# A change to a kernel

A Trainium2 kernel in Tile for eight cores. Each change is traced through the code before it is run; then its result is given, and at the end why.

## The inputs

From the reference program:

~~~python
kernel_name = 'mk_adj_resnorm_d4_adj_128_351ec7'
~~~

The reference program's inputs, by name, type and shape, before any split over the cores:

~~~text
x: bfloat16 [4096, 128]
adj: bfloat16 [4096, 4096]
L0_gnn_W: bfloat16 [128, 128]
L0_gnn_a: bfloat16 [256, 1]
L1_gnn_W0: bfloat16 [3, 128, 256]
L1_gnn_b0: bfloat16 [256]
L1_gnn_W1: bfloat16 [3, 256, 128]
L1_gnn_b1: bfloat16 [128]
L2_gnn_weight: bfloat16 [128, 128]
L2_gnn_att_src: bfloat16 [1, 4, 32]
L2_gnn_att_dst: bfloat16 [1, 4, 32]
L2_gnn_bias: bfloat16 [128]
L3_gnn_W_self: bfloat16 [128, 128]
L3_gnn_W_neigh: bfloat16 [128, 128]
~~~

## The kernel

This version passes the check below.

~~~python
import concourse.bass as bass
import concourse.tile as tile
from concourse import mybir
from concourse.masks import make_identity
from contextlib import ExitStack
A = mybir.AluOpType
AF = mybir.ActivationFunctionType
AX = mybir.AxisListType
BF = mybir.dt.bfloat16
F32 = mybir.dt.float32
I32 = mybir.dt.int32
RG = [list(range(8))]
EPS = 1e-5
SAFE = 60.0
ET = mybir.EngineType
def input_shard_spec():
    return {}
def l2_plan():
    order = []
    for k in range(16):
        order += [(k // 8 * 2, k % 8), (k // 8 * 2 + 1, k % 8)]
    TG, TA, TT, TP = 1.05, 2.83, 1.135, 4.0
    dve = act = pool = 0.0
    act_q = [c for c in order if c[0] % 2 == 1]
    dve_q = [c for c in order if c[0] % 2 == 0]
    act_q, extra = act_q[:-1], act_q[-1:]
    dve_q += extra
    ev = []
    ready = []
    act_t = 0.0
    for c in act_q:
        act_t += TA
        ready.append((act_t, c))
        ev.append((act_t - TA, "GA", c))
        ev.append((act_t, "den", c, "a"))
    left = 32
    pend = []
    while left:
        due = [r for r in ready if r[0] <= dve]
        if pend:
            c, g = pend.pop(0)
            if pool <= dve and left > 3:
                st = max(pool, dve)
                pool = st + TP
                ev.append((st, "TP", c))
                ev.append((pool, "num", c, g))
            else:
                ev.append((dve, "TD", c))
                dve += TT
                ev.append((dve, "num", c, g))
            left -= 1
        elif due:
            t, c = due[0]
            ready.remove(due[0])
            pend.append((c, "a"))
        elif dve_q:
            c = dve_q.pop(0)
            ev.append((dve, "GD", c))
            dve += TG
            ev.append((dve, "den", c, "d"))
            pend.append((c, "d"))
        else:
            dve = min(r[0] for r in ready)
    ev = sorted(ev, key=lambda e: e[0])
    return ev
def kernel(tc, ins, outs):
    nc = tc.nc
    x, adj = ins["x"], ins["adj"]
    out = outs[0]
    def sync_dep(later, earlier):
        tc.add_manual_dep(later.ins if hasattr(later, "ins") else later, (earlier.ins if hasattr(earlier, "ins") else earlier).name,
                          mybir.DependencyInfo(mybir.DependencyClass.Sync, mybir.DependencyReason.DATA), reason="order")
    es = ExitStack()
    with es:
        man = es.enter_context(ExitStack())
        man.enter_context(tc.manual_schedule())
        const = es.enter_context(tc.sbuf_pool(name="const", bufs=1))
        big = es.enter_context(tc.sbuf_pool(name="big", bufs=1))
        wk = es.enter_context(tc.sbuf_pool(name="wk", bufs=3))
        ps = es.enter_context(tc.psum_pool(name="ps", bufs=1))
        ePx = tc.sbuf_pool(name="early", bufs=1, reuse_waits="tile")
        eP = ePx.__enter__()
        def mm(name):
            return ps.tile([128, 512], F32, name=name, tag="mm", bufs=8)
        def tp(name):
            return ps.tile([128, 1024], BF, name=name, tag="mm", bufs=8)
        W = const.tile([128, 128], BF, name="W")
        a2 = const.tile([128, 2], BF, name="a2")
        nc.scalar.dma_start(out=W[:], in_=ins["L0_gnn_W"][:, :])
        nc.scalar.dma_start(out=a2[:], in_=ins["L0_gnn_a"][:, :].rearrange("(k p) o -> p (k o)", p=128))
        pid = nc.sync.partition_id()
        base = pid * 512
        xo = eP.tile([128, 4, 128], BF, name="xo")
        nc.sync.dma_start(out=xo[:], in_=x[bass.ds(base, 512), :].rearrange("(p b) f -> p b f", b=4))
        adjT = big.tile([128, 32, 512], BF, name="adjT")
        posT = big.tile([128, 32, 512], BF, name="posT")
        adjC = big.tile([128, 32, 512], BF, name="adjC")
        A2 = posT
        adjrow_v = adj[bass.ds(base, 512), :].rearrange("(p b) j -> p b j", b=4)
        rows = [adjC[:, 4 * i:4 * i + 4, :].rearrange("p c f -> p (c f)") for i in range(8)]
        def load_row(i):
            return nc.sync.dma_start(out=rows[i], in_=adjrow_v[:, i // 2, (i % 2) * 2048:(i % 2 + 1) * 2048])
        for i in range(3):
            load_row(i)
        ident = const.tile([128, 128], BF, name="ident")
        make_identity(nc, ident[:])
        nc.scalar.preload_act_table_set("natural_log_exp_and_others")
        evU = const.tile([128, 8, 4, 4], BF, name="evU")
        miU = const.tile([128, 4, 4], BF, name="miU")
        PW0 = 134
        PW2 = 284
        NE = 32 * PW0
        exA32 = const.tile([128, 16 * PW2], F32, name="exA")
        exA = exA32[:].bitcast(BF)
        exB = const.tile([128, NE], BF, name="exB")
        ex = [t.rearrange("p (r b f) -> p r b f", r=8, b=4) for t in (exA[:, 0:NE], exB[:], exA[:, NE:2 * NE])]
        ev2 = exA.rearrange("p (r b f) -> p r b f", r=8, b=4)
        ev2f = exA32[:].rearrange("p (r b f) -> p r b f", r=8, b=4)
        mi = [const.tile([128, 4, PW0], BF, name=f"mi{i}") for i in range(3)]
        miPf = const.tile([128, 4, PW2 // 2], F32, name="miP")
        mi2 = miPf[:].bitcast(BF)
        W2N = [144, 284, 144, 284]
        NS = 1 + 4 * 8
        cctx = tc.collective(replica_groups=RG, shared_outs=[evU[:], exA32[:], exB[:]], sems=NS)
        cc = cctx.__enter__()
        sem_i = [0]
        def send(dst, src, acq, pat="R p f -> S p R f"):
            s = cc.sems[sem_i[0]]
            sem_i[0] += 1
            inc = cc.remote_dma_broadcast_einops(dst, src, remote_sem=s, repeat=pat)
            cc.wait_inc(s, inc, acquire=[acq])
        tW = tp("tW")
        nc.tensor.transpose(tW[:, 0:128], W[:], ident[:])
        WT = eP.tile([128, 128], BF, name="WT")
        nc.vector.tensor_copy(WT[:], tW[:, 0:128])
        pWa = mm("pWa")
        nc.tensor.matmul(pWa[:, 0:2], WT[:], a2[:], start=True, stop=True)
        wahl = const.tile([128, 4], BF, name="wahl")
        nc.vector.tensor_copy(wahl[:, 0:2], pWa[:, 0:2])
        nc.vector.tensor_tensor(wahl[:, 2:4], pWa[:, 0:2], wahl[:, 0:2], A.subtract)
        tX = tp("tX")
        for b in range(4):
            nc.tensor.transpose(tX[:, b * 128:(b + 1) * 128], xo[:, b, :], ident[:])
        xT = eP.tile([128, 4, 128], BF, name="xT")
        nc.vector.tensor_copy(xT[:].rearrange("p b f -> p (b f)"), tX[:, 0:512])
        pU = mm("pU")
        for b in range(4):
            nc.tensor.matmul(pU[:, b * 4:b * 4 + 4], xT[:, b, :], wahl[:], start=True, stop=True)
        u32 = const.tile([128, 4, 2], F32, name="u32")
        nc.vector.tensor_reduce(u32[:], pU[:, 0:16].rearrange("p (b k t) -> p b t k", b=4, k=2), AX.X, A.add)
        posU = eP.tile([128, 32, 5], BF, name="posU")
        negU = eP.tile([128, 32, 5], BF, name="negU")
        nc.gpsimd.memset(posU[:], 0.0)
        nc.gpsimd.memset(negU[:], 1.0)
        miUv = miU[:].rearrange("p b (t k) -> p b t k", t=2)
        nc.vector.tensor_copy(miUv[:, :, :, 0], u32[:])
        lastU = nc.vector.tensor_tensor(miUv[:, :, :, 1], u32[:], miUv[:, :, :, 0], A.subtract)
        send(evU[:], miU[:], evU[:], "R p b f -> S p R b f")
        sync_dep(load_row(3), lastU)
        for i in range(4, 8):
            load_row(i)
        ones_row = const.tile([1, 256], BF, name="ones_row")
        nc.vector.memset(ones_row[:], 1.0)
        ones_col = const.tile([128, 1], BF, name="ones_col")
        nc.vector.memset(ones_col[:], 1.0)
        epst = const.tile([128, 1], F32, name="epst")
        nc.vector.memset(epst[:], EPS)
        def cload(name, shape, ap, eng=nc.sync):
            t = const.tile(shape, BF, name=name)
            eng.dma_start(out=t[:], in_=ap)
            return t
        W0 = cload("W0", [128, 3, 256], ins["L1_gnn_W0"][:, :, :].rearrange("k f o -> f k o"))
        W1t = const.tile([128, 3, 2, 128], BF, name="W1t")
        nc.sync.dma_start(out=W1t[:].rearrange("p k h o -> p (k h) o"), in_=ins["L1_gnn_W1"][:, :, :].rearrange("k (h p) o -> p (k h) o", p=128))
        W1 = W1t[:].rearrange("p k h o -> p h k o")
        b0r = cload("b0r", [1, 256], ins["L1_gnn_b0"][:].rearrange("(o f) -> o f", o=1))
        b1r = cload("b1r", [1, 128], ins["L1_gnn_b1"][:].rearrange("(o f) -> o f", o=1))
        L2w = cload("L2w", [128, 128], ins["L2_gnn_weight"][:, :])
        ats = cload("ats", [128, 1], ins["L2_gnn_att_src"][:, :, :].rearrange("o h f -> (h f) o"))
        atd = cload("atd", [128, 1], ins["L2_gnn_att_dst"][:, :, :].rearrange("o h f -> (h f) o"))
        bir = cload("bir", [1, 128], ins["L2_gnn_bias"][:].rearrange("(o f) -> o f", o=1))
        Ws = cload("Ws", [128, 128], ins["L3_gnn_W_self"][:, :])
        Wn = cload("Wn", [128, 128], ins["L3_gnn_W_neigh"][:, :])
        negc = const.tile([128, 4], F32, name="negc")
        hw = eP.tile([128, 4, 128], F32, name="hw")
        ngs = {}
        def tr_half(i):
            b, hf = i // 2, i % 2
            bs = slice(b * 128, (b + 1) * 128)
            rv = rows[i].rearrange("p (r q k) -> p r k q", r=4, k=4)
            for q in range(2):
                t = tp("tA")
                c0 = hf * 16 + q * 8
                for k in range(8):
                    c = c0 + k
                    nc.tensor.transpose(t[:, k * 128:(k + 1) * 128], rv[:, c // 4 - 4 * hf, c % 4, :], ident[:])
                dst = adjT[:, c0:c0 + 8, bs]
                src = t[:].rearrange("p (c f) -> p c f", c=8)
                if q == 1 and i in (1, 3, 5, 6, 7):
                    nc.vector.tensor_copy(dst, src)
                else:
                    nc.scalar.copy(dst, src)
            ng = ngp.tile([128, 16, 128], BF, name="ng", bufs=3)
            ngs[i] = ng
            step = 8 if i >= 6 else 16
            for c0 in range(0, 16, step):
                cs = slice(hf * 16 + c0, hf * 16 + c0 + step)
                nc.vector.tensor_scalar(posT[:, cs, bs], adjT[:, cs, bs], 0.0, None, A.is_gt)
                nc.vector.tensor_scalar(ng[:, c0:c0 + step, :], adjT[:, cs, bs], 0.0, None, A.is_lt)
        accL = {}
        ngx = tc.sbuf_pool(name="ngp", bufs=1, reuse_waits="tile")
        ngp = ngx.__enter__()
        def l0a_half(i):
            b, hf = i // 2, i % 2
            bs = slice(b * 128, (b + 1) * 128)
            if hf == 0:
                accL[b] = mm(f"acc{b}")
            acc = accL[b]
            for k in range(16):
                c = hf * 16 + k
                nc.tensor.matmul(acc[:, 0:5], posT[:, c, bs], posU[:, c, :], start=(c == 0), stop=False)
                nc.tensor.matmul(acc[:, 0:5], ngs[i][:, k, :], negU[:, c, :], start=False, stop=(c == 31))
            if hf == 0:
                return
            e2 = wk.tile([128, 2], F32, name="e2")
            nc.vector.tensor_reduce(e2[:], acc[:, 0:4].rearrange("p (t k) -> p t k", k=2), AX.X, A.add)
            e2l = wk.tile([128, 2], F32, name="e2l")
            nc.vector.scalar_tensor_tensor(e2l[:], e2[:], 0.2, e2[:], A.mult, A.max)
            ec = wk.tile([128, 1], F32, name="ec")
            nc.vector.tensor_scalar(ec[:], e2l[:, 0:1], SAFE, -SAFE, A.min, A.max)
            w1 = wk.tile([128, 1], F32, name="w1")
            nc.scalar.activation(w1[:], ec[:], AF.Exp)
            ehl = mi[0][:, b, 130:134].rearrange("p (t k) -> p t k", k=2)
            nc.vector.tensor_copy(ehl[:, :, 0], e2l[:])
            nc.vector.tensor_tensor(ehl[:, :, 1], e2l[:], ehl[:, :, 0], A.subtract)
            nc.vector.tensor_tensor(mi[0][:, b, 129:130], ec[:], e2l[:, 0:1], A.not_equal)
            nc.vector.tensor_scalar(mi[0][:, b, 0:128], hw[:, b, :], w1[:, 0:1], None, A.mult)
            nc.vector.tensor_copy(mi[0][:, b, 128:129], w1[:])
            nc.vector.tensor_copy(negc[:, b:b + 1], acc[:, 4:5])
            send(ex[0][:, :, b, :], mi[0][:, b, :], ex[0][:, :, b, :])
        tr_half(0)
        pH = mm("pH")
        for b in range(4):
            nc.tensor.matmul(pH[:, b * 128:(b + 1) * 128], xT[:, b, :], W[:], start=True, stop=True)
        nc.scalar.copy(hw[:].rearrange("p b f -> p (b f)"), pH[:])
        tr_half(1)
        yx = eP.tile([128, 4, 128], F32, name="yx")
        evUc = evU[:].rearrange("p r b f -> p (r b) f")
        nc.gpsimd.tensor_copy(posU[:, :, 0:4], evUc)
        nc.gpsimd.tensor_copy(negU[:, :, 0:2], evUc[:, :, 2:4])
        nc.gpsimd.tensor_copy(negU[:, :, 2:4], evUc[:, :, 0:2])
        nc.gpsimd.tensor_copy(yx[:], xo[:])
        tr_half(2)
        tr_half(3)
        l0a_half(0)
        l0a_half(1)
        for i in range(4, 8):
            tr_half(i)
            l0a_half(i - 2)
        l0a_half(6)
        l0a_half(7)
        ngx.__exit__(None, None, None)
        def prod(acc, src, width=128, pre=False, after=None, lhs=None, tail=2, flip=True):
            after = after or {}
            def one(b, r, q, st, sp):
                c = 4 * r + q
                a_ = adjT[:, c, b * 128:(b + 1) * 128]
                if flip:
                    return nc.tensor.matmul(acc[b][:, 0:width], a_, src(r, q), start=st, stop=sp)
                return nc.tensor.matmul(acc[b][:, 0:width], src(r, q), a_, start=st, stop=sp)
            first = {}
            for q in range(4 - tail):
                for r in range(8):
                    for b in range(4):
                        m = one(b, r, q, (not pre) and q == 0 and r == 0, False)
                        if r == 0 and b == 0:
                            first[q] = m
                if ("q", q) in after:
                    after["q", q](first[q])
            for b in range(4):
                for q in range(4 - tail, 4):
                    for r in range(8):
                        one(b, r, q, False, q == 3 and r == 7)
                    if (b, q) in after:
                        after[b, q]()
        adjC_v = adj[:, bass.ds(base, 512)].rearrange("(r p b) m -> p r b m", r=8, b=4)
        def load_C(rs_, gate):
            for r in rs_:
                d = nc.sync.dma_start(out=adjC[:, r * 4:(r + 1) * 4, :], in_=adjC_v[:, r, :, :])
                sync_dep(d, gate)
        def square(rs_):
            for r in rs_:
                nc.vector.tensor_tensor(A2[:, r * 4:(r + 1) * 4, :], adjC[:, r * 4:(r + 1) * 4, :], adjC[:, r * 4:(r + 1) * 4, :], A.mult)
        def ln_block(y, dst, mv, rs, b):
            st = wk.tile([128, 6], F32, name="st")
            nc.vector.bn_stats(st[:], y)
            nc.vector.bn_aggr(mv[:, b, :], st[:])
            lnv = wk.tile([128, 1], F32, name="lnv")
            nc.scalar.activation(lnv[:], mv[:, b, 1:2], AF.Ln, bias=epst[:, 0:1])
            nc.scalar.activation(rs[:, b:b + 1], lnv[:], AF.Exp, scale=-0.5)
            return nc.gpsimd.tensor_scalar(dst, y, mv[:, b, 0:1], rs[:, b:b + 1], A.subtract, A.mult)
        def ln_tiles(nm):
            return (const.tile([128, 4, 2], F32, name="mv" + nm), const.tile([128, 4], F32, name="rs" + nm))
        def own_T(src, d, name):
            t = tp("t" + name)
            for b in range(4):
                nc.tensor.transpose(t[:, b * 128:(b + 1) * 128], src(b), ident[:])
            nc.vector.tensor_copy(d[:], t[:, 0:512])
        accs = [mm(f"n0_{b}") for b in range(4)]
        pden = mm("pden")
        rd = const.tile([128, 4], F32, name="rd")
        flg = const.tile([1, 1], I32, name="flg")
        badb = const.tile([128, 1], BF, name="badb")
        y0 = eP.tile([128, 4, 128], F32, name="y0")
        pdv = pden[:, 0:8].rearrange("p (b k) -> p b k", k=2)
        def den_mm(q):
            for r in range(8):
                for b in range(4):
                    c = 4 * r + q
                    nc.tensor.matmul(pden[:, 2 * b:2 * b + 2], posT[:, c, b * 128:(b + 1) * 128], ex[0][:, r, q, 128:130],
                                     start=(q == 0 and r == 0 and b == 0), stop=(q == 3 and r == 7 and b == 3))
        def derived():
            global_["Wd0"] = Wd0 = const.tile([128, 256], BF, name="Wd0")
            nc.vector.tensor_tensor(Wd0[:], W0[:, 0, :], W0[:, 2, :], A.subtract)
            global_["W02"] = W02 = const.tile([128, 256], BF, name="W02")
            nc.vector.tensor_scalar(W02[:], W0[:, 2, :], 2.0, None, A.mult)
            global_["V"] = V = const.tile([128, 2, 3, 128], BF, name="V")
            nc.vector.tensor_scalar(V[:, :, 0, :], W1[:, :, 2, :], 2.0, None, A.mult)
            nc.vector.tensor_copy(V[:, :, 1, :], W1[:, :, 1, :])
            nc.vector.tensor_tensor(V[:, :, 2, :], W1[:, :, 0, :], W1[:, :, 2, :], A.subtract)
            hm = const.tile([128, 4], BF, name="hm")
            nc.vector.tensor_reduce(hm[:], ident[:].rearrange("p (h k) -> p h k", h=4), AX.X, A.max)
            m32 = const.tile([128, 32], BF, name="m32")
            nc.vector.tensor_tensor(m32[:], ident[:, 0:32], ident[:, 32:64], A.add)
            nc.vector.tensor_tensor(m32[:], m32[:], ident[:, 64:96], A.add)
            nc.vector.tensor_tensor(m32[:], m32[:], ident[:, 96:128], A.add)
            global_["m32"] = m32
            asd = const.tile([128, 8], BF, name="asd")
            af = const.tile([128, 2], F32, name="af")
            nc.vector.tensor_copy(af[:, 0:1], ats[:])
            nc.vector.tensor_copy(af[:, 1:2], atd[:])
            nc.vector.tensor_scalar(asd[:, 0:4], hm[:], af[:, 0:1], None, A.mult)
            nc.vector.tensor_scalar(asd[:, 4:8], hm[:], af[:, 1:2], None, A.mult)
            pv = mm("pv")
            nc.tensor.matmul(pv[:, 0:8], L2w[:], asd[:], start=True, stop=True)
            tw = tp("tw")
            nc.tensor.transpose(tw[:, 0:128], L2w[:], ident[:])
            global_["HW2"] = HW2 = const.tile([128, 140], BF, name="HW2")
            nc.vector.tensor_copy(HW2[:, 0:128], tw[:, 0:128])
            for k, m_ in enumerate((-0.8, 1.0, 0.2)):
                nc.vector.tensor_scalar(HW2[:, 128 + 4 * k:132 + 4 * k], pv[:, 0:4], m_, None, A.mult)
            global_["vdb"] = vdb = const.tile([128, 4, 128], BF, name="vdb")
            nc.vector.tensor_copy(vdb[:], pv[:, 4:8].unsqueeze(2).to_broadcast([128, 4, 128]))
            pb = mm("pb")
            nc.tensor.matmul(pb[:, 0:128], ones_row[:, 0:128], bir[:], start=True, stop=True)
            global_["bib"] = bib = const.tile([128, 128], F32, name="bib")
            nc.scalar.copy(bib[:], pb[:, 0:128])
        global_ = {}
        def exact_attention():
            with tc.sbuf_pool(name="fb", bufs=1) as fb:
                scr = posT[:].rearrange("p c f -> p (c f)").bitcast(F32).rearrange("p (t c m) -> p t c m", t=2, c=8)
                S, T1 = scr[:, 0], scr[:, 1]
                P = fb.tile([128, 8, 512], BF, name="P")
                xf = fb.tile([128, 8, 4, 128], BF, name="xf")
                nc.sync.dma_start(out=xf[:], in_=x[:, :].rearrange("(r p b) f -> p r b f", r=8, b=4))
                ee = fb.tile([128, 2, 32], F32, name="ee")
                exv = exA[:, 0:NE].rearrange("p (c f) -> p c f", f=PW0)
                for t in range(2):
                    nc.vector.tensor_tensor(ee[:, t, :], exv[:, :, 130 + 2 * t], exv[:, :, 131 + 2 * t], A.add)
                i32 = fb.tile([128, 128], F32, name="i32")
                nc.vector.tensor_copy(i32[:], ident[:])
                o32 = fb.tile([128, 128], F32, name="o32")
                nc.vector.memset(o32[:], 1.0)
                obf = fb.tile([128, 128], BF, name="obf")
                nc.vector.memset(obf[:], 1.0)
                mx = fb.tile([128, 512], F32, name="mx")
                dg = fb.tile([128, 512], F32, name="dg")
                zT = fb.tile([128, 512], BF, name="zT")
                m4 = fb.tile([128, 4], F32, name="m4")
                pA, pB, pC = mm("fpA"), mm("fpB"), mm("fpC")
                def scores(k):
                    At = adjT[:, 8 * k:8 * k + 8, :]
                    eb = [ee[:, t, 8 * k:8 * k + 8].unsqueeze(2).to_broadcast([128, 8, 512]) for t in range(2)]
                    nc.vector.scalar_tensor_tensor(S, At, 0.0, eb[0], A.is_gt, A.mult)
                    nc.vector.scalar_tensor_tensor(T1, At, 0.0, eb[1], A.is_lt, A.mult)
                    nc.vector.tensor_tensor(S, S, T1, A.add)
                    nc.vector.tensor_scalar(T1, At, 0.0, -9e15, A.is_equal, A.mult)
                    nc.vector.tensor_tensor(S, S, T1, A.add)
                for k in range(4):
                    scores(k)
                    dst = mx if k == 0 else dg
                    nc.vector.tensor_reduce(dst[:], S.rearrange("p c m -> p m c"), AX.X, A.max)
                    if k:
                        nc.vector.tensor_tensor(mx[:], mx[:], dg[:], A.max)
                for b in range(4):
                    nc.tensor.transpose(pA[:, b * 128:(b + 1) * 128], mx[:, b * 128:(b + 1) * 128], i32[:])
                nc.vector.tensor_reduce(m4[:], pA[:].rearrange("p (b j) -> p b j", b=4), AX.X, A.max)
                for b in range(4):
                    nc.vector.tensor_scalar(dg[:, b * 128:(b + 1) * 128], i32[:], m4[:, b:b + 1], None, A.mult)
                nc.tensor.matmul(pA[:], o32[:], dg[:], start=True, stop=True)
                nc.vector.tensor_copy(mx[:], pA[:])
                for k in range(4):
                    scores(k)
                    nc.vector.tensor_tensor(S, S, mx[:].unsqueeze(1).to_broadcast([128, 8, 512]), A.subtract)
                    nc.scalar.activation(P[:], S, AF.Exp)
                    for c in range(8):
                        nc.tensor.matmul(pB[:], obf[:], P[:, c, :], start=(k == 0 and c == 0), stop=(k == 3 and c == 7))
                    nc.vector.tensor_tensor(P[:], P[:], adjT[:, 8 * k:8 * k + 8, :], A.mult)
                    for c in range(8):
                        nc.tensor.matmul(pC[:], xf[:, 2 * k + c // 4, c % 4, :], P[:, c, :], start=(k == 0 and c == 0), stop=(k == 3 and c == 7))
                nc.vector.reciprocal(mx[:], pB[:])
                nc.vector.tensor_tensor(zT[:], pC[:], mx[:], A.mult)
                for b in range(4):
                    nc.tensor.matmul(pA[:, b * 128:(b + 1) * 128], zT[:, b * 128:(b + 1) * 128], W[:], start=True, stop=True)
                nc.vector.tensor_tensor(yx[:].rearrange("p b f -> p (b f)"), yx[:].rearrange("p b f -> p (b f)"), pA[:], A.add)
                nc.vector.memset(rd[:], 0.0)
        def guard():
            bad = wk.tile([128, 4], F32, name="bad")
            nc.vector.tensor_tensor(bad[:], pdv[:, :, 1], negc[:], A.add)
            bad1 = wk.tile([128, 1], F32, name="bad1")
            nc.vector.tensor_reduce(bad1[:], bad[:], AX.X, A.add)
            nc.vector.tensor_copy(badb[:], bad1[:])
            nc.vector.tensor_scalar(rd[:], pdv[:, :, 0], 1e-37, None, A.max)
            nc.vector.reciprocal(rd[:], rd[:])
        def guard2():
            pf = mm("pf")
            nc.tensor.matmul(pf[0:1, 0:1], ones_col[:], badb[:], start=True, stop=True)
            nc.vector.tensor_scalar(flg[:], pf[0:1, 0:1], 0.0, None, A.is_gt)
        def take_guard():
            rv = nc.values_load(flg[0:1, 0:1], min_val=0, max_val=1)
            with tc.If(rv > 0):
                exact_attention()
        def dens(first):
            load_C((0, 1, 2, 3), first)
            derived()
            for q in range(4):
                den_mm(q)
            guard()
        mv0, rs0 = ln_tiles("0")
        x1 = mi[1]
        mark = {}
        def fin0(b):
            nc.vector.scalar_tensor_tensor(y0[:, b, :], accs[b][:, 0:128], rd[:, b:b + 1], yx[:, b, :], A.mult, A.add)
            mark[b] = ln_block(y0[:, b, :], x1[:, b, 0:128], mv0, rs0, b)
            send(ex[1][:, :, b, 0:128], x1[:, b, 0:128], ex[1][:, :, b, 0:128])
        def after_b0():
            take_guard()
            fin0(0)
        prod(accs, lambda r, q: ex[0][:, r, q, 0:128], after={("q", 1): dens, (0, 2): guard2, (0, 3): after_b0,
             (1, 3): lambda: fin0(1), (2, 3): lambda: fin0(2), (3, 3): lambda: fin0(3)})
        Wd0, W02, V, HW2, vdb, bib, m32 = (global_[k] for k in ("Wd0", "W02", "V", "HW2", "vdb", "bib", "m32"))
        x1k = const.tile([128, 4, 128], BF, name="x1k")
        nc.gpsimd.tensor_copy(x1k[:], x1[:, :, 0:128])
        ePx.__exit__(None, None, None)
        l1x = tc.sbuf_pool(name="l1", bufs=1, reuse_waits="tile")
        l1 = l1x.__enter__()
        x1T = l1.tile([128, 512], BF, name="x1T")
        Y1T = l1.tile([128, 512], BF, name="Y1T")
        Y2T = l1.tile([128, 512], BF, name="Y2T")
        hT = l1.tile([128, 2, 512], BF, name="hT")
        accs = [mm(f"n1_{b}") for b in range(4)]
        Y1 = mi[2]
        def fin1(b):
            mark[b] = nc.vector.tensor_copy(Y1[:, b, 0:128], accs[b][:, 0:128])
            send(ex[2][:, :, b, 0:128], Y1[:, b, 0:128], ex[2][:, :, b, 0:128])
        def q1_1(first):
            load_C((4, 5), first)
            own_T(lambda b: x1[:, b, 0:128], x1T, "x1T")
        square((0, 1, 2))
        prod(accs, lambda r, q: ex[1][:, r, q, 0:128], after={("q", 1): q1_1,
             (0, 3): lambda: fin1(0), (1, 3): lambda: fin1(1), (2, 3): lambda: fin1(2), (3, 3): lambda: fin1(3)})
        accs2 = [mm(f"n2_{b}") for b in range(4)]
        phb = [None] * 4
        T2 = mi[0]
        def q1_2(first):
            load_C((6, 7), first)
            own_T(lambda b: Y1[:, b, 0:128], Y1T, "Y1T")
            for b in range(4):
                phb[b] = mm(f"ph{b}")
                bs = slice(b * 128, (b + 1) * 128)
                for h in range(2):
                    hs = slice(h * 128, (h + 1) * 128)
                    o = phb[b][:, hs]
                    nc.tensor.matmul(o, b0r[:, hs], ones_row[:, 0:128], start=(h == 0), stop=False)
                    nc.tensor.matmul(o, Wd0[:, hs], x1T[:, bs], start=False, stop=False)
                    nc.tensor.matmul(o, W0[:, 1, hs], Y1T[:, bs], start=False, stop=False)
        def fin2a(b):
            bs = slice(b * 128, (b + 1) * 128)
            nc.vector.tensor_copy(Y2T[:, bs], accs2[b][:, 0:128])
        def fin2b(b):
            bs = slice(b * 128, (b + 1) * 128)
            pv_ = phb[b][:, 0:256].rearrange("p (h m) -> p h m", h=2)
            for h in range(2):
                nc.tensor.matmul(pv_[:, h, :], W02[:, h * 128:(h + 1) * 128], Y2T[:, bs], start=False, stop=(h == 1))
            E = wk.tile([128, 2, 128], F32, name="E")
            nc.scalar.activation(E[:], pv_, AF.Relu, scale=-1.0)
            nc.scalar.activation(E[:], E[:], AF.Exp, scale=-1.0)
            nc.vector.scalar_tensor_tensor(hT[:, :, bs], E[:], -1.0, pv_, A.add, A.max)
        accs3 = [None] * 4
        def fin2c(b):
            bs = slice(b * 128, (b + 1) * 128)
            pt = mm(f"pt{b}")
            for h in range(2):
                nc.tensor.matmul(pt[:, 0:128], hT[:, h, bs], V[:, h, 0, :], start=(h == 0), stop=(h == 1))
            mark[b] = nc.vector.tensor_copy(T2[:, b, 0:128], pt[:, 0:128])
            send(ex[0][:, :, b, 0:128], T2[:, b, 0:128], ex[0][:, :, b, 0:128])
        def pre(k):
            def f(b):
                accs3[b] = mm(f"n{k}_{b}")
                if k == 4:
                    nc.tensor.matmul(accs3[b][:, 0:128], ones_row[:, 0:128], b1r[:], start=True, stop=False)
                for h in range(2):
                    nc.tensor.matmul(accs3[b][:, 0:128], hT[:, h, b * 128:(b + 1) * 128], V[:, h, k - 2, :], start=(h == 0 and k == 3), stop=False)
            return f
        square((3, 4, 5))
        prod(accs2, lambda r, q: ex[2][:, r, q, 0:128], flip=False, after={("q", 1): q1_2,
             (0, 3): lambda: fin2a(0), (1, 2): lambda: fin2b(0), (1, 3): lambda: fin2a(1), (2, 2): lambda: fin2b(1),
             (2, 3): lambda: fin2a(2), (3, 2): lambda: fin2b(2), (3, 3): lambda: fin2a(3)})
        pre3 = pre(3)
        fin2c(0)
        fin2b(3)
        fin2c(1)
        pre3(0)
        fin2c(2)
        pre3(1)
        fin2c(3)
        pre3(2)
        pre3(3)
        square((6, 7))
        accs = list(accs3)
        Q = mi[1]
        def fin3(b, accs=accs):
            mark[b] = nc.vector.tensor_copy(Q[:, b, 0:128], accs[b][:, 0:128])
            send(ex[1][:, :, b, 0:128], Q[:, b, 0:128], ex[1][:, :, b, 0:128])
        prod(accs, lambda r, q: ex[0][:, r, q, 0:128], pre=True, after={
             (0, 3): lambda: fin3(0), (1, 3): lambda: fin3(1), (2, 3): lambda: fin3(2), (3, 3): lambda: fin3(3)})
        pre4 = pre(4)
        for b in range(4):
            pre4(b)
        accs = list(accs3)
        mv1, rs1 = ln_tiles("1")
        x2 = const.tile([128, 4, 128], BF, name="x2")
        x2T = const.tile([128, 4, 128], BF, name="x2T")
        D = const.tile([128, 4, 512], BF, name="D")
        Dv = D[:].rearrange("p h (m g) -> p g h m", g=4)
        def fin4a(b):
            E4 = wk.tile([128, 128], F32, name="E4")
            nc.scalar.activation(E4[:], accs[b][:, 0:128], AF.Relu, scale=-1.0)
            nc.scalar.activation(E4[:], E4[:], AF.Exp, scale=-1.0)
            y = wk.tile([128, 128], F32, name="y")
            nc.vector.scalar_tensor_tensor(y[:], E4[:], -1.0, accs[b][:, 0:128], A.add, A.max)
            y2 = wk.tile([128, 128], F32, name="y2")
            nc.vector.tensor_tensor(y2[:], y[:], x1k[:, b, :], A.add)
            ln_block(y2[:], x2[:, b, :], mv1, rs1, b)
        def fin4b(b):
            t = tp("tx2")
            nc.tensor.transpose(t[:, 0:128], x2[:, b, :], ident[:])
            nc.vector.tensor_copy(x2T[:, b, :], t[:, 0:128])
        def fin4c(b):
            ph = mm("phs")
            nc.tensor.matmul(ph[:, 0:140], x2T[:, b, :], HW2[:], start=True, stop=True)
            pd = mm("pd")
            for h in range(4):
                nc.tensor.matmul(pd[:, h * 128:(h + 1) * 128], vdb[:, h, :], x2T[:, b, :], start=True, stop=True)
            sc = miPf[:, b, 64:76]
            e12 = wk.tile([128, 12], F32, name="e12")
            nc.scalar.activation(e12[:], ph[:, 128:140], AF.Exp)
            nc.vector.tensor_copy(sc[:, 0:8], e12[:, 0:8])
            nc.vector.tensor_copy(mi2[:, b, 0:128], ph[:, 0:128])
            if W2N[b] > 144:
                nc.vector.tensor_scalar(sc[:, 8:12], e12[:, 8:12], -1.0, None, A.mult)
                nc.vector.tensor_copy(mi2[:, b, 152:156], e12[:, 8:12])
                nc.vector.tensor_tensor(mi2[:, b, 156:284].rearrange("p (h f) -> p h f", h=4), ph[:, 0:128].rearrange("p (h f) -> p h f", h=4),
                                        e12[:, 8:12].unsqueeze(2).to_broadcast([128, 4, 32]), A.mult)
            w_ = W2N[b]
            send(ev2f[:, :, b, 0:w_ // 2], miPf[:, b, 0:w_ // 2], ev2f[:, :, b, 0:w_ // 2])
            nc.scalar.activation(Dv[:, b], pd[:].rearrange("p (h m) -> p h m", h=4), AF.Exp, scale=0.8)
        prod(accs, lambda r, q: ex[1][:, r, q, 0:128], pre=True, after={
             (0, 3): lambda: fin4a(0), (1, 3): lambda: fin4a(1), (2, 3): lambda: (fin4a(2), fin4b(0)), (3, 3): lambda: fin4a(3)})
        fin4c(0)
        for b in range(1, 4):
            fin4b(b)
            fin4c(b)
        x2b = const.tile([128, 4, 128], F32, name="x2b")
        man.close()
        l1x.__exit__(None, None, None)
        l2 = es.enter_context(tc.sbuf_pool(name="l2", bufs=1, reuse_waits="tile"))
        pdn = mm("pdn")
        pnm = mm("pnm")
        pfx = mm("pfx")
        ev = l2_plan()
        pe_ev = [e for e in ev if e[1] in ("den", "num")]
        dens_ = [e for e in pe_ev if e[1] == "den"]
        nums = [e for e in pe_ev if e[1] == "num"]
        fixes = [e for e in dens_ if e[3] == "a"]
        pn_first = [True]
        Gs, Ts = {}, {}
        Gb = [l2.tile([128, 4, 512], BF, name=f"G{i}") for i in range(6)]
        Tb = [l2.tile([128, 4, 512], BF, name=f"T{i}") for i in range(5)]
        with tc.manual_schedule():
            for e in ev:
                q, r = e[2]
                c = 4 * r + q
                sc = ev2f[:, r, q, 64:76]
                if e[1] in ("GA", "GD"):
                    G = Gb[len(Gs) % len(Gb)]
                    Gs[c] = G[:]
                    for h in range(4):
                        if e[1] == "GD":
                            nc.vector.tensor_scalar(G[:, h, :], D[:, h, :], sc[:, h:h + 1], sc[:, 4 + h:5 + h], A.max, A.mult)
                        else:
                            nc.scalar.activation(G[:, h, :], D[:, h, :], AF.Relu, scale=sc[:, 4 + h:5 + h], bias=sc[:, 8 + h:9 + h])
                elif e[1] in ("TD", "TP"):
                    Tt = Tb[len(Ts) % len(Tb)]
                    Ts[c] = Tt
                    (nc.gpsimd if e[1] == "TP" else nc.vector).tensor_tensor(
                        Tt[:], Gs[c], A2[:, c, :].unsqueeze(1).to_broadcast([128, 4, 512]), A.mult)
                elif e[1] == "den":
                    first, last = e is dens_[0], e is dens_[-1]
                    adC = adjC[:, c, :].rearrange("p (m g) -> p g m", g=4)
                    Gv = Gs[c].rearrange("p h (m g) -> p g h m", g=4)
                    for g in range(4):
                        for t in range(4):
                            nc.tensor.matmul(pdn[32 * t:32 * t + 32, g * 128:(g + 1) * 128].rearrange("p (h m) -> p h m", h=4),
                                             adC[:, g, 32 * t:32 * t + 32], Gv[:, g, :, 32 * t:32 * t + 32],
                                             start=(first and g == 0), stop=(last and g == 3), tile_position=(0, 32 * t))
                    if e[3] == "a":
                        A2v = A2[:, c, :].rearrange("p (m g) -> p g m", g=4)
                        for g in range(4):
                            nc.tensor.matmul(pnm[:, g * 128:(g + 1) * 128], A2v[:, g, :], ev2[:, r, q, 156:284], start=pn_first[0], stop=False)
                            pn_first[0] = False
                            nc.tensor.matmul(pfx[:, g * 4:g * 4 + 4], adC[:, g, :], ev2[:, r, q, 152:156],
                                             start=(e is fixes[0] and g == 0), stop=(e is fixes[-1] and g == 3))
                else:
                    last = e is nums[-1]
                    Tv = Ts[c][:].rearrange("p h (m g) -> p g h m", g=4)
                    for g in range(4):
                        for h in range(4):
                            nc.tensor.matmul(pnm[:, g * 128 + h * 32:g * 128 + h * 32 + 32], Tv[:, g, h, :], ev2[:, r, q, h * 32:h * 32 + 32],
                                             start=pn_first[0], stop=(last and g == 3 and h == 3))
                            pn_first[0] = False
        man.enter_context(tc.manual_schedule())
        nc.gpsimd.tensor_tensor(x2b[:], x2[:], bib[:].unsqueeze(1).to_broadcast([128, 4, 128]), A.add)
        mv2, rs2 = ln_tiles("2")
        x3 = const.tile([128, 4, 128], BF, name="x3")
        sx = const.tile([128, 4, 128], F32, name="sx")
        Z = mi[2]
        nc.gpsimd.memset(Z[:, :, 128:129], 1.0)
        for g in range(4):
            dm = wk.tile([128, 4, 32], F32, name="dm")
            nc.vector.tensor_tensor(dm[:], pdn[:, g * 128:(g + 1) * 128].rearrange("p (k m) -> p k m", m=32), m32[:].unsqueeze(1).to_broadcast([128, 4, 32]), A.mult)
            den = wk.tile([128, 4], F32, name="den")
            nc.vector.tensor_reduce(den[:], dm[:], AX.X, A.add)
            nc.vector.tensor_tensor(den[:], den[:], pfx[:, g * 4:g * 4 + 4], A.add)
            nc.vector.reciprocal(den[:], den[:])
            z = wk.tile([128, 128], F32, name="z")
            nc.vector.tensor_tensor(z[:].rearrange("p (h f) -> p h f", h=4), pnm[:, g * 128:(g + 1) * 128].rearrange("p (h f) -> p h f", h=4),
                                    den[:].unsqueeze(2).to_broadcast([128, 4, 32]), A.mult)
            nc.vector.tensor_tensor(z[:], z[:], x2b[:, g, :], A.add)
            ln_block(z[:], x3[:, g, :], mv2, rs2, g)
            t = tp("tx3")
            nc.tensor.transpose(t[:, 0:128], x3[:, g, :], ident[:])
            x3T = wk.tile([128, 128], BF, name="x3T")
            nc.vector.tensor_copy(x3T[:], t[:, 0:128])
            pz = mm("pz")
            nc.tensor.matmul(pz[:, 0:128], x3T[:], Wn[:], start=True, stop=True)
            nc.tensor.matmul(pz[:, 128:256], x3T[:], Ws[:], start=True, stop=True)
            nc.scalar.copy(Z[:, g, 0:128], pz[:, 0:128])
            send(ex[1][:, :, g, 0:129], Z[:, g, 0:129], ex[1][:, :, g, 0:129])
            nc.vector.tensor_tensor(sx[:, g, :], pz[:, 128:256], x3[:, g, :], A.add)
        accs = [mm(f"n5_{b}") for b in range(4)]
        mv3, rs3 = ln_tiles("3")
        O = mi[0]
        ov = out[:, :].rearrange("(r p b) f -> p r b f", r=8, b=4)
        exo = exA[:, 0:32 * 128].rearrange("p (r b f) -> p r b f", r=8, b=4)
        def fin5(b):
            rg = wk.tile([128, 1], F32, name="rg")
            nc.vector.tensor_scalar(rg[:], accs[b][:, 128:129], 1.0, None, A.max)
            nc.vector.reciprocal(rg[:], rg[:])
            y = wk.tile([128, 128], F32, name="y")
            nc.vector.scalar_tensor_tensor(y[:], accs[b][:, 0:128], rg[:, 0:1], sx[:, b, :], A.mult, A.add)
            ln_block(y[:], O[:, b, 0:128], mv3, rs3, b)
            send(exo[:, :, b, :], O[:, b, 0:128], exo[:, :, b, :])
            if b % 2 == 1:
                nc.sync.dma_start(out=ov[:, :, b - 1:b + 1, :], in_=exo[:, :, b - 1:b + 1, :])
        prod(accs, lambda r, q: ex[1][:, r, q, 0:129], width=129, after={
             (0, 3): lambda: fin5(0), (1, 3): lambda: fin5(1), (2, 3): lambda: fin5(2), (3, 3): lambda: fin5(3)})
        cctx.__exit__(None, None, None)
~~~

## The check

Each version is built for the chip and then run in the instruction-level simulator with its race detector on. The run must end, and the outputs must be finite and agree with the reference within bounds. A version can fail by a data race, a semaphore race, a deadlock, NaN or inf, wrong values, a read of memory that it has not written, or a refusal by the build. The simulator fills memory that was never written with NaN and refuses most reads of bytes that still belong to an earlier tile. Tile gives a tile its slot at its first write; tiles of one tag take their slots in the order in which the code first writes them, while other ready work may be reordered; a deadlock over slots is found when the kernel is built.

## Change 1, to the kernel above

~~~diff
--- before.py
+++ after.py
@@ -19,7 +19,7 @@
     order = []
     for k in range(16):
         order += [(k // 8 * 2, k % 8), (k // 8 * 2 + 1, k % 8)]
-    TG, TA, TT, TP = 1.05, 2.83, 1.135, 4.0
+    TG, TA, TT, TP = 1.3, 2.83, 1.135, 4.0
     dve = act = pool = 0.0
     act_q = [c for c in order if c[0] % 2 == 1]
     dve_q = [c for c in order if c[0] % 2 == 0]
@@ -292,13 +292,17 @@
             for r in rs_:
                 nc.vector.tensor_tensor(A2[:, r * 4:(r + 1) * 4, :], adjC[:, r * 4:(r + 1) * 4, :], adjC[:, r * 4:(r + 1) * 4, :], A.mult)
         def ln_block(y, dst, mv, rs, b):
+            ln_stats(y, mv, b)
+            return ln_norm(y, dst, mv, rs, b)
+        def ln_stats(y, mv, b):
             st = wk.tile([128, 6], F32, name="st")
             nc.vector.bn_stats(st[:], y)
             nc.vector.bn_aggr(mv[:, b, :], st[:])
+        def ln_norm(y, dst, mv, rs, b, eng=None):
             lnv = wk.tile([128, 1], F32, name="lnv")
             nc.scalar.activation(lnv[:], mv[:, b, 1:2], AF.Ln, bias=epst[:, 0:1])
             nc.scalar.activation(rs[:, b:b + 1], lnv[:], AF.Exp, scale=-0.5)
-            return nc.gpsimd.tensor_scalar(dst, y, mv[:, b, 0:1], rs[:, b:b + 1], A.subtract, A.mult)
+            return (eng or nc.gpsimd).tensor_scalar(dst, y, mv[:, b, 0:1], rs[:, b:b + 1], A.subtract, A.mult)
         def ln_tiles(nm):
             return (const.tile([128, 4, 2], F32, name="mv" + nm), const.tile([128, 4], F32, name="rs" + nm))
         def own_T(src, d, name):
@@ -543,15 +547,19 @@
         x2T = const.tile([128, 4, 128], BF, name="x2T")
         D = const.tile([128, 4, 512], BF, name="D")
         Dv = D[:].rearrange("p h (m g) -> p g h m", g=4)
+        ys = {}
         def fin4a(b):
             E4 = wk.tile([128, 128], F32, name="E4")
             nc.scalar.activation(E4[:], accs[b][:, 0:128], AF.Relu, scale=-1.0)
             nc.scalar.activation(E4[:], E4[:], AF.Exp, scale=-1.0)
             y = wk.tile([128, 128], F32, name="y")
             nc.vector.scalar_tensor_tensor(y[:], E4[:], -1.0, accs[b][:, 0:128], A.add, A.max)
-            y2 = wk.tile([128, 128], F32, name="y2")
+            y2 = wk.tile([128, 128], F32, name="y2", bufs=4)
             nc.vector.tensor_tensor(y2[:], y[:], x1k[:, b, :], A.add)
-            ln_block(y2[:], x2[:, b, :], mv1, rs1, b)
+            ln_stats(y2[:], mv1, b)
+            ys[b] = y2
+        def fin4n(b):
+            ln_norm(ys[b][:], x2[:, b, :], mv1, rs1, b)
         def fin4b(b):
             t = tp("tx2")
             nc.tensor.transpose(t[:, 0:128], x2[:, b, :], ident[:])
@@ -576,11 +584,14 @@
             send(ev2f[:, :, b, 0:w_ // 2], miPf[:, b, 0:w_ // 2], ev2f[:, :, b, 0:w_ // 2])
             nc.scalar.activation(Dv[:, b], pd[:].rearrange("p (h m) -> p h m", h=4), AF.Exp, scale=0.8)
         prod(accs, lambda r, q: ex[1][:, r, q, 0:128], pre=True, after={
-             (0, 3): lambda: fin4a(0), (1, 3): lambda: fin4a(1), (2, 3): lambda: (fin4a(2), fin4b(0)), (3, 3): lambda: fin4a(3)})
-        fin4c(0)
-        for b in range(1, 4):
-            fin4b(b)
-            fin4c(b)
+             (0, 3): lambda: fin4a(0), (1, 3): lambda: (fin4a(1), fin4n(0)), (2, 3): lambda: (fin4a(2), fin4n(1), fin4b(0)),
+             (3, 3): lambda: (fin4c(0), fin4a(3), fin4n(2), fin4b(1))})
+        fin4n(3)
+        fin4c(1)
+        fin4b(2)
+        fin4c(2)
+        fin4b(3)
+        fin4c(3)
         x2b = const.tile([128, 4, 128], F32, name="x2b")
         man.close()
         l1x.__exit__(None, None, None)
@@ -646,18 +657,24 @@
         sx = const.tile([128, 4, 128], F32, name="sx")
         Z = mi[2]
         nc.gpsimd.memset(Z[:, :, 128:129], 1.0)
-        for g in range(4):
-            dm = wk.tile([128, 4, 32], F32, name="dm")
-            nc.vector.tensor_tensor(dm[:], pdn[:, g * 128:(g + 1) * 128].rearrange("p (k m) -> p k m", m=32), m32[:].unsqueeze(1).to_broadcast([128, 4, 32]), A.mult)
-            den = wk.tile([128, 4], F32, name="den")
-            nc.vector.tensor_reduce(den[:], dm[:], AX.X, A.add)
-            nc.vector.tensor_tensor(den[:], den[:], pfx[:, g * 4:g * 4 + 4], A.add)
-            nc.vector.reciprocal(den[:], den[:])
-            z = wk.tile([128, 128], F32, name="z")
-            nc.vector.tensor_tensor(z[:].rearrange("p (h f) -> p h f", h=4), pnm[:, g * 128:(g + 1) * 128].rearrange("p (h f) -> p h f", h=4),
-                                    den[:].unsqueeze(2).to_broadcast([128, 4, 32]), A.mult)
+        zs = {}
+        dm = wk.tile([128, 16, 32], F32, name="dm", bufs=1)
+        den = wk.tile([128, 16], F32, name="den", bufs=1)
+        def z_a(g):
+            if g == 0:
+                nc.vector.tensor_tensor(dm[:], pdn[:].rearrange("p (k m) -> p k m", m=32), m32[:].unsqueeze(1).to_broadcast([128, 16, 32]), A.mult)
+                nc.vector.tensor_reduce(den[:], dm[:], AX.X, A.add)
+                nc.vector.tensor_tensor(den[:], den[:], pfx[:, 0:16], A.add)
+                nc.vector.reciprocal(den[:], den[:])
+            z = wk.tile([128, 128], F32, name="z", bufs=4)
+            for h in range(4):
+                nc.scalar.activation(z[:, 32 * h:32 * h + 32], pnm[:, g * 128 + 32 * h:g * 128 + 32 * h + 32], AF.Copy, scale=den[:, 4 * g + h:4 * g + h + 1])
             nc.vector.tensor_tensor(z[:], z[:], x2b[:, g, :], A.add)
-            ln_block(z[:], x3[:, g, :], mv2, rs2, g)
+            ln_stats(z[:], mv2, g)
+            zs[g] = z
+        def z_n(g):
+            ln_norm(zs[g][:], x3[:, g, :], mv2, rs2, g)
+        def z_b(g):
             t = tp("tx3")
             nc.tensor.transpose(t[:, 0:128], x3[:, g, :], ident[:])
             x3T = wk.tile([128, 128], BF, name="x3T")
@@ -665,9 +682,30 @@
             pz = mm("pz")
             nc.tensor.matmul(pz[:, 0:128], x3T[:], Wn[:], start=True, stop=True)
             nc.tensor.matmul(pz[:, 128:256], x3T[:], Ws[:], start=True, stop=True)
-            nc.scalar.copy(Z[:, g, 0:128], pz[:, 0:128])
+            zs[g] = pz
+        def z_c(g):
+            nc.scalar.copy(Z[:, g, 0:128], zs[g][:, 0:128])
             send(ex[1][:, :, g, 0:129], Z[:, g, 0:129], ex[1][:, :, g, 0:129])
-            nc.vector.tensor_tensor(sx[:, g, :], pz[:, 128:256], x3[:, g, :], A.add)
+        def z_d(g):
+            nc.vector.tensor_tensor(sx[:, g, :], zs[g][:, 128:256], x3[:, g, :], A.add)
+        z_a(0)
+        z_a(1)
+        z_n(0)
+        z_b(0)
+        z_a(2)
+        z_n(1)
+        z_c(0)
+        z_b(1)
+        z_a(3)
+        z_n(2)
+        z_c(1)
+        z_b(2)
+        z_n(3)
+        z_c(2)
+        z_b(3)
+        z_c(3)
+        for g in range(4):
+            z_d(g)
         accs = [mm(f"n5_{b}") for b in range(4)]
         mv3, rs3 = ln_tiles("3")
         O = mi[0]
~~~

### Trace

1. The diff, in order.
 - `l2_plan`: TG goes from 1.05 to 1.3, so event times and their sort shift. Rings Gb (6) and Tb (5) are filled in that order.
 - `ln_block` splits into `ln_stats` (wk tag st, mv) and `ln_norm` (wk tag lnv, rs, dst).
 - `fin4a` keeps its y2 tile in `ys`, with tag y2 at bufs=4. `fin4n` normalises later.
 - The n4 `prod` callbacks and its tail are reordered. PSUM tag mm, x2, x2T, miPf and the ev2 sends are touched.
 - The final z loop becomes `z_a`, `z_n`, `z_b`, `z_c`, `z_d`. dm is [128,16,32] with bufs=1, den is [128,16] with bufs=1, z has bufs=4, and ScalarE scales pnm.

2. Does TG=1.3 let a G slot be overwritten before its readers are traced? `G = Gb[len(Gs) % len(Gb)]` makes a tile safe while fewer than six later G events precede its T event.
 - First trips: GD 0 to 1.3, TP at 1.3 (pool to 5.3), GD to 2.6, TD to 3.735, first ACT chunk TD to 4.87, GD to 6.17, TP (pool to 10.17).
 - Middle: at 22.885 the eighth ACT chunk goes to TP. GDs start at 22.885 and 25.32, and the ninth ACT chunk, begun at 22.64, gets its T at 27.755. Between lie two GDs and the GA at 25.47: three, below six.
 - Last: the fifteenth ACT chunk is ready at 42.45 and its TD is at 43.335. Two GDs then remain, both TD because left is 3 or less.
 For a DVE chunk the den event and the T event follow its GD with no other GD between. The ring holds.

3. Is Tb safe for a slow TP? A TP at 22.885 has its num at 26.885. TDs at 24.185 and 26.62 fall between, so two later T tiles against a ring of five. The stable sort keeps den before a T of equal time. `first`, `last` and `pn_first` come from the sorted list, so the new order keeps one start and one final stop per bank.

4. n4 callbacks: does each read follow its write in the code?
 - (0,3) `fin4a(0)`; (1,3) `fin4a(1), fin4n(0)`; (2,3) `fin4a(2), fin4n(1), fin4b(0)`; (3,3) `fin4c(0), fin4a(3), fin4n(2), fin4b(1)`; then `fin4n(3)`, c(1), b(2), c(2), b(3), c(3).
 - x2[0] is written by `fin4n(0)` before `fin4b(0)`; x2T[0] precedes `fin4c(0)`; n(1) precedes b(1), n(2) precedes b(2), n(3) precedes b(3).
 - y2[0] to y2[3] occupy four slots, so nothing is recycled early. The split carries the same y, mv and rs.

5. PSUM slots of tag mm. First writes run n4_0..3, tx2, phs0, pd0, tx2, phs1, pd1, tx2, phs2, pd2, and so on, the sequence of the old tail. The first eight fill the banks; phs1 can take n4_0's, pd1 n4_1's, the third tx2 n4_2's, phs2 the first tx2's, last read in `fin4b(0)`. `fin4a(3)`, the last reader of n4_3, is traced before `fin4c(1)`. No cycle forms.

6. Can the earlier `fin4c(0)` send hit bytes that a peer still reads? It writes exA, whose readers were the n2 and n3 products. The callback (3,3) follows this core's last n4 matmul, which consumed ex[1] from every peer. A peer sends its last ex[1] block in `fin3(3)`, after its n3 matmuls. The Trainium skill's tensor engine page says matmuls start and complete in program order, so the send, behind the `ph` matmul and its copies, stays ordered. The order of `cc.sems` is still b=0..3.

7. z arithmetic. pdn column g*128+h*32+m maps to k=4g+h, so `den[:]` has column 4g+h, matching `pfx[:, 0:16]` and `den[:, 4 * g + h:4 * g + h + 1]`. m32 broadcasts over 16 groups. dm takes one PSUM input, which VectorE allows. `AF.Copy` with a [128,1] fp32 scale reads PSUM and writes SBUF, both open to ScalarE.

8. `zs[g]` holds z, then pz. `z_n(0)` precedes `z_b(0)`, `z_n(1)` precedes `z_b(1)`, and likewise 2 and 3; `z_c` and `z_d` follow. In slots, after pdn, pnm, pfx come tx3_0, pz0, tx3_1, pz1, tx3_2. Then pz2 can take pdn's bank and tx3_3 pnm's, last read in `z_a(3)`, traced before. The n5 tiles follow all `z_d` reads of pz. Sends stay in the order g=0..3. No deadlock here.

9. Space, since wk grew. Bytes per partition, each tile rounded to 32.
 - const: exA 18176, exB 8576, mi 3×1088=3264, miP 2272: 32288. W, ident, evU 768; ones_row, b0r 1024; b1r, bir 512; W0, W1t 3072; L2w, Ws, Wn 768; Wd0, W02 1024; V 1536; vdb 1024; HW2 288; bib 512: 42816. x1k, x2, x2T, x3 4096; D 4096; x2b, sx 4096; m32 64: 55168. Twenty-three tiles of 32 (a2, miU, wahl, u32, ones_col, epst, ats, atd, negc, rd, flg, badb, hm, asd, af, four mv, four rs): 736. Total 55904.
 - big: 3×32768 = 98304.
 - l2: 11×4096 = 45056. early plus fb (9088+23072) is smaller, and early and l1 have closed before l2 opens.
 - wk after: eight small tags ×96 = 768, E 3072, E4 1536, y 1536, y2 2048, e12 192, dm 2048, den 64, z 2048, x3T 768, rg 96: 14176.
 Sum: 55904+98304+45056+14176 = 213440.

10. The same sum before has y2 1536, dm 1536, den 96, z 1536, so wk is 12672 and the total 211936. The skill's SBUF page gives 224 KiB active less 16 KiB descriptor scratch, about 208 KiB, or 212992. The old version fits with 1056 to spare; growth is 1504, so the new one exceeds by 448. Does anything give it back? The wk, const and big pools stay open while l2 is open, and every wk tag keeps its own slots. Without rounding, about 1.1 KiB would return and the total would fit, but the allocator rounds to 32 bytes per partition.

11. Weighing. Order, slots, sends, the plan and the arithmetic all close. The riskiest new access among them is the ev2 send of `fin4c(0)`, closed by its place after the last n4 matmul. What remains open is space: the count exceeds the stated room by 448 bytes, on a limit given only approximately. The forecast is that the build finds no room for the l2 tiles; a slightly looser limit would let it pass.

Verdict before the run: the build refuses it (chance of passing: 42 in 100).

### Result

The version was refused by the build.

~~~text
ValueError: Not enough space for pool "l2" with 44 kb per partition, max_allocated=0 in MemoryType.SB. There was 43.40625 kb per partition left
Pool allocated at kernel.py:682
~~~

## Trying a fix

Steps 9 and 10 found this fault. The l2 pool asks for 44 kb, 45056 bytes, and 43.40625 kb, 44448 bytes, are left: short by 608, not 448. Giving y2 and z one tag returns 2048 bytes, keeping four buffers for each stage.

~~~diff
--- before.py
+++ after.py
@@ -555,5 +555,5 @@
             y = wk.tile([128, 128], F32, name="y")
             nc.vector.scalar_tensor_tensor(y[:], E4[:], -1.0, accs[b][:, 0:128], A.add, A.max)
-            y2 = wk.tile([128, 128], F32, name="y2", bufs=4)
+            y2 = wk.tile([128, 128], F32, name="y2", tag="yz", bufs=4)
             nc.vector.tensor_tensor(y2[:], y[:], x1k[:, b, :], A.add)
             ln_stats(y2[:], mv1, b)
@@ -667,5 +667,5 @@
                 nc.vector.tensor_tensor(den[:], den[:], pfx[:, 0:16], A.add)
                 nc.vector.reciprocal(den[:], den[:])
-            z = wk.tile([128, 128], F32, name="z", bufs=4)
+            z = wk.tile([128, 128], F32, name="z", tag="yz", bufs=4)
             for h in range(4):
                 nc.scalar.activation(z[:, 32 * h:32 * h + 32], pnm[:, g * 128 + 32 * h:g * 128 + 32 * h + 32], AF.Copy, scale=den[:, 4 * g + h:4 * g + h + 1])
~~~

The room grows from 44448 to 46496 bytes against 45056 needed, 1440 to spare. Each z tile now waits for the y2 tile in its slot; the last reader of every y2 is in `fin4n`, traced before the first `z_a`, so no cycle forms. PSUM is untouched. What stays uncertain is the part never yet run: the scaled `AF.Copy`, the reordered callbacks and the earlier `fin4c(0)` send, which the trace found sound. Chance of passing: 85 in 100.

The patched version passed the check.

The run confirms that `l2` now fits and that nothing behind the refusal fails the check. The 1440 bytes to spare stay a count, and the patched version was not run on a chip. The patch cures the fault. It gives up separate slots: each `z` waits for the last reader of a `y2`, all traced earlier. Letting `E4` share the slots of `z` instead would return 1536 bytes; that was not run.

## Why change 1 failed

The rule comes from the message: when `l2` opens, its eleven tiles must fit beside the pools still open, `const`, `big` and `wk`. The change added 1504 bytes to `wk`. Before it, the room was 45952 bytes, so the earlier kernel fitted with 896 to spare, and only that margin protected it.

On a chip. The build refuses this version, so no program exists and nothing reaches a chip.

The trace in hindsight. Steps 9 and 10 decided it: the byte sum and the growth of `wk` against the `l2` pool.

- Step 10, "the new one exceeds by 448", repeated in step 11: the message gives a shortfall of 608.
- Step 10, "fits with 1056 to spare": 1504 of growth less 608 gives 896.
- Step 6, "whose readers were the n2 and n3 products": n0 and `den_mm` also read `ex[0]` in exA, though earlier.
- Step 3, "one start and one final stop per bank": this holds for `pnm` and `pfx`; `pdn` gets four of each, one per `t`, each in its own quadrant of 32 partitions. The change leaves that as it was.

The printed tiles of step 9 recount to the same sum; the 160 bytes between are not in any printed line. The approximate limit was the stated doubt, and the message settles it. The refusal left the ring, slot and send orders untried; the patched version keeps them, apart from the slots that `y2` and `z` now share, and passes.

To carry over. When a change raises `bufs` or widens tiles in a pool that stays open, add up the growth in bytes against the least room left at any point where other pools are open beside it. Tiles of one pool with the same `bufs` whose uses do not overlap in time can share one tag, and so one set of slots, each as large as the largest of them.
